# A change to a kernel

A Trainium2 kernel in Tile. Each change is traced through the code before it is run; then its result is given, and at the end why.

## The inputs

From the reference program:

~~~python
kernel_name = 'mk_prb_d1_jaxref_r8_c9dc63'
_drawn_inputs = setup_inputs
def setup_inputs(seed: int=0):
    np.random.seed(seed)
    _w = jnp.asarray
    def _L0_attn_setup():
        import jax, jax.numpy as jnp
        import numpy as np
        HEADS = 16
        SCALE = 8.0
        EPS = 1e-12
        def _l2norm(t):
            n = jnp.sqrt(jnp.sum(t * t, axis=-1, keepdims=True))
            return t / jnp.maximum(n, EPS)
        key = jax.random.key(seed)
        k0, k1, k2, k3, k4 = jax.random.split(key, 5)
        b, n, d = (1, 512, 128)
        w_scale = 1.0 / np.sqrt(d)
        return {'x': jax.random.normal(k0, (b, n, d), dtype=jnp.float32), 'Wq': jax.random.normal(k1, (d, d), dtype=jnp.float32) * w_scale, 'Wk': jax.random.normal(k2, (d, d), dtype=jnp.float32) * w_scale, 'Wv': jax.random.normal(k3, (d, d), dtype=jnp.float32) * w_scale, 'Wo': jax.random.normal(k4, (d, d), dtype=jnp.float32) * w_scale}
    _L0_attn_in = _L0_attn_setup()
    def _L0_ffn_setup():
        import jax, jax.numpy as jnp
        import numpy as np
        B, S, H, M, E, K = (4, 256, 128, 512, 8, 2)
        key = jax.random.key(seed)
        ks = jax.random.split(key, 6)
        x = jax.random.normal(ks[0], (B, S, H), dtype=jnp.float32)
        Wr = jax.random.normal(ks[1], (E, H), dtype=jnp.float32) * (1.0 / np.sqrt(H))
        W1 = jax.random.normal(ks[2], (E, M, H), dtype=jnp.float32) * np.sqrt(2.0 / (H + M))
        b1 = jax.random.normal(ks[3], (E, M), dtype=jnp.float32) * 1e-06
        W2 = jax.random.normal(ks[4], (E, H, M), dtype=jnp.float32) * np.sqrt(2.0 / (H + M))
        b2 = jax.random.normal(ks[5], (E, H), dtype=jnp.float32) * 1e-06
        return {'x': x, 'Wr': Wr, 'W1': W1, 'b1': b1, 'W2': W2, 'b2': b2}
    _L0_ffn_in = _L0_ffn_setup()
    _d = {'L0_attn_x': _L0_attn_in['x'], 'L0_attn_Wq': _L0_attn_in['Wq'], 'L0_attn_Wk': _L0_attn_in['Wk'], 'L0_attn_Wv': _L0_attn_in['Wv'], 'L0_attn_Wo': _L0_attn_in['Wo'], 'L0_ffn_Wr': _L0_ffn_in['Wr'], 'L0_ffn_W1': _L0_ffn_in['W1'], 'L0_ffn_b1': _L0_ffn_in['b1'], 'L0_ffn_W2': _L0_ffn_in['W2'], 'L0_ffn_b2': _L0_ffn_in['b2']}
    _x0 = _d['L0_attn_x']
    _d['L0_attn_x'] = jax.random.normal(jax.random.fold_in(jax.random.key(seed), 1), (16, 512, 128), dtype=_x0.dtype)
    del _x0
    return _d
def setup_inputs(seed=0):
    import zlib
    import numpy as np
    out = dict(_drawn_inputs(seed))
    spreads = {}
    factors = {}
    for name, (base, spread) in spreads.items():
        noise = np.random.default_rng([zlib.crc32(name.encode()), seed]).standard_normal(out[name].shape)
        drawn = base * np.exp(spread * noise) if base else spread * noise
        out[name] = jnp.asarray(drawn.astype(out[name].dtype))
    for name, factor in factors.items():
        out[name] = (out[name] * factor).astype(out[name].dtype)
    return out
~~~

## The kernel

This version passes the check below.

~~~python
from contextlib import ExitStack
from types import SimpleNamespace
import concourse.bass as bass
import concourse.tile as tile
from concourse import mybir
from concourse.bass import ts
from concourse.masks import make_identity
from concourse._compat import with_exitstack
F32 = mybir.dt.float32
I32 = mybir.dt.int32
AF = mybir.ActivationFunctionType
ALU = mybir.AluOpType
AX = mybir.AxisListType
PSUM = bass.MemoryType.PSUM
HEADS = 16
SCALE = 8.0
L2_EPS = 1e-12
LN_EPS = 1e-5
@with_exitstack
def attention_moe_kernel(
    ctx: ExitStack,
    tc: tile.TileContext,
    x: bass.AP,
    wq: bass.AP,
    wk: bass.AP,
    wv: bass.AP,
    wo: bass.AP,
    wrT: bass.AP,
    w1T: bass.AP,
    b1T: bass.AP,
    w2T: bass.AP,
    b2: bass.AP,
    out: bass.AP,
):
    nc = tc.nc
    B, S, D = x.shape
    E = wrT.shape[1]
    M = w1T.shape[2]
    P = 128
    NC = S // P
    NM = M // P
    DH = D // HEADS
    VW = 12
    TB = 32
    NQKV = 3 * D
    NG = 4
    GB = 4
    LAG = 2
    PAIR = 5
    PER = NG // 2 * PAIR
    T = B * S
    NT = B * NC
    BT = 2 * P
    NB = 2 * T // BT + E - 1
    NR = 3
    NFILL = -(-NB * BT // (P * NR))
    SLOTS = NFILL * P * NR
    ROW = D + 4
    FIRST = B - 3
    AHEAD = (FIRST - 1) // 2
    const = ctx.enter_context(tc.tile_pool(name="const", bufs=1))
    keep = ctx.enter_context(tc.tile_pool(name="keep", bufs=1))
    x_sb = []
    def load_x(b):
        t = keep.tile([P, NC, D], F32, tag=f"x{b}", name=f"x{b}")
        nc.sync.dma_start(t, x[b].rearrange("(c p) d -> p c d", p=P))
        x_sb.append(t)
    wall = const.tile([P, NQKV], F32, name="wall")
    wr_sb = const.tile([P, 32], F32, name="wr_sb")
    wo_sb = const.tile([P, D], F32, name="wo_sb")
    b1_sb = const.tile([P, E, NM], F32, name="b1_sb")
    nc.vector.memset(wr_sb, 0.0)
    nc.scalar.dma_start(wr_sb[:, :E], wrT)
    for n, w in enumerate((wq, wk, wv)):
        nc.scalar.dma_start(wall[:, n * D : (n + 1) * D], w)
    nc.scalar.dma_start(wo_sb, wo)
    nc.scalar.dma_start(b1_sb, b1T)
    for b in range(B):
        load_x(b)
    dram = ctx.enter_context(
        tc.tile_pool(name="dram", bufs=1, space=bass.MemoryType.DRAM)
    )
    slots = dram.tile([SLOTS, ROW], F32, name="slots")
    results = dram.tile([2 * T, D], F32, name="results")
    ident = const.tile([P, P], F32, name="ident")
    make_identity(nc, ident)
    hm4 = const.tile([P, NG, P // (NG * DH)], F32, name="hm4")
    nc.gpsimd.memset(hm4, 1.0)
    for sign, base in ((1, 0), (-1, DH - 1)):
        nc.gpsimd.affine_select(
            out=hm4,
            in_=hm4,
            compare_op=ALU.is_ge,
            fill=0.0,
            base=base,
            pattern=[[-sign * DH, NG], [-sign * NG * DH, P // (NG * DH)]],
            channel_multiplier=sign,
        )
    hmask = const.tile([P, NG], F32, name="hmask")
    nc.vector.tensor_reduce(hmask, hm4, AX.X, ALU.add)
    causal = const.tile([P, P], F32, name="causal")
    nc.gpsimd.memset(causal, 1.0)
    nc.gpsimd.affine_select(
        out=causal, in_=causal, compare_op=ALU.is_ge, fill=0.0, base=0,
        pattern=[[1, P]], channel_multiplier=-1,
    )
    tri = const.tile([P, E, E], F32, name="tri")
    nc.gpsimd.memset(tri, 1.0)
    nc.gpsimd.affine_select(
        out=tri,
        in_=tri,
        compare_op=ALU.is_gt,
        fill=0.0,
        base=0,
        pattern=[[1, E], [-1, E]],
        channel_multiplier=0,
    )
    xnT2 = [
        keep.tile([P, 2, S], F32, tag=f"xnT{b}", name=f"xnT{b}") for b in range(0, B, 2)
    ]
    xnT = [xnT2[b // 2][:, b % 2] for b in range(B)]
    pos = keep.tile([P, 2, NT], I32, name="pos")
    bexp = keep.tile([P, NB], F32, name="bexp")
    bexp_i = keep.tile([P, NB], I32, name="bexp_i")
    bias1 = keep.tile([P, NB, NM], F32, name="bias1")
    pool = lambda name, bufs, **kw: ctx.enter_context(
        tc.tile_pool(name=name, bufs=bufs, **kw)
    )
    p1 = pool("p1", 1)
    p2 = pool("p2", 2)
    sm = pool("sm", 2)
    exp_p = pool("exp_p", 4)
    ps_sim = pool("ps_sim", 3, space=PSUM)
    ps_av = pool("ps_av", 1, space=PSUM)
    ps_m = pool("ps_m", 1, space=PSUM)
    av = ps_av.tile([P, S], F32, name="av")
    nc.vector.memset(av, 0.0)
    def misc(name):
        return ps_m.tile([P, 512], F32, tag="misc", name=name)
    def SIM(name):
        return ps_sim.tile([P, 2, S], F32, tag="sim", name=name)[:, 0]
    vaugs = [
        p1.tile([P, NC, HEADS, VW], F32, tag=f"vaug{n}", name=f"vaug{n}") for n in range(2)
    ]
    rctx = ExitStack()
    rs = rctx.enter_context(tc.tile_pool(name="rs", bufs=1))
    rows_all = rs.tile([P, NT, ROW], F32, name="rows")
    rows = [rows_all[:, b * NC : (b + 1) * NC] for b in range(B)]
    lg = rs.tile([P, NT, E], F32, name="lg")
    wsel = rs.tile([P, 2, NT], F32, name="wsel")
    sels = [rs.tile([P, NT, E], F32, tag=f"sel{k}", name=f"sel{k}") for k in range(2)]
    st = rs.tile([P, NT, 6], F32, name="st")
    rstd = rs.tile([P, NT], F32, name="rstd")
    shift = rs.tile([P, NT], F32, name="shift")
    ones = rs.tile([P, P], F32, name="ones")
    upper = rs.tile([P, P], F32, name="upper")
    count_up = rs.tile([P, NB], I32, name="count_up")
    iota_b = rs.tile([P, NB], F32, name="iota_b")
    steps_bt = rs.tile([P, T // BT], F32, name="steps_bt")
    back_e = rs.tile([P, E], F32, name="back_e")
    def scratch(name, n):
        return rs.tile([P, NB * E], F32, tag="scratch", name=name, bufs=2)[:, :n]
    def stats(b):
        for c in range(NC):
            nc.vector.bn_stats(st[:, b * NC + c], x_sb[b][:, c])
    def newton(y, var, t, steps=3):
        for _ in range(steps):
            nc.vector.tensor_mul(t, y, y)
            nc.vector.tensor_mul(t, t, var)
            nc.vector.scalar_tensor_tensor(y, t, 1.5, y, ALU.add, ALU.mult)
    def guess(y, var):
        nc.vector.tensor_scalar(
            y.bitcast(I32), var.bitcast(I32), -0.5, float(0x5F3759DF), ALU.mult, ALU.add
        )
        nc.vector.tensor_single_scalar(var, var, -0.5, ALU.mult)
    def scales(b0, b1, root):
        cols = slice(b0 * NC, b1 * NC)
        n = (b1 - b0) * NC
        have = {}
        even, odd = st[:, cols, 1], st[:, cols, 4]
        def variance():
            dif = have["dif"] = sm.tile([P, n], F32, tag="dif", name=f"dif{b0}")
            var = have["var"] = sm.tile([P, n], F32, tag="var", name=f"var{b0}")
            nc.vector.tensor_sub(dif, even, odd)
            nc.vector.tensor_mul(var, dif, dif)
            nc.vector.scalar_tensor_tensor(
                var, var, D / 4.0, st[:, cols, 2], ALU.mult, ALU.add
            )
            nc.vector.tensor_add(var, var, st[:, cols, 5])
            nc.vector.tensor_scalar(var, var, 1.0 / D, LN_EPS, ALU.mult, ALU.add)
            if root:
                nc.scalar.activation(var, var, AF.Sqrt)
        def first():
            guess(rstd[:, cols], have["var"])
            newton(rstd[:, cols], have["var"], have["dif"], 1)
        def second():
            newton(rstd[:, cols], have["var"], have["dif"], 2)
        def shifts():
            if root:
                nc.vector.reciprocal(rstd[:, cols], have["var"])
            dif = have["dif"]
            nc.vector.tensor_add(dif, even, odd)
            nc.vector.scalar_tensor_tensor(
                shift[:, cols], dif, -0.5, rstd[:, cols], ALU.mult, ALU.mult
            )
        return [variance, shifts] if root else [variance, first, second, shifts]
    def normalise(b, engines):
        for c, engine in enumerate(engines):
            i = b * NC + c
            to, what = rows[b][:, c, :D], x_sb[b][:, c]
            by, less = rstd[:, i : i + 1], shift[:, i : i + 1]
            if engine is nc.scalar:
                nc.scalar.activation(to, what, AF.Identity, bias=less, scale=by)
            elif engine is nc.vector:
                nc.vector.tensor_scalar(to, what, by, less, ALU.mult, ALU.add)
            else:
                on_pool(nc.gpsimd.tensor_scalar, to, what, by, less, ALU.mult, ALU.add)
    def turn_x(b, bank, copy):
        for c in range(NC):
            nc.tensor.transpose(bank[:, ts(c, P)], rows[b][:, c, :D], ident)
        copy(xnT[b], bank)
    turned = {}
    def logits(b0):
        lt = misc(f"lt{b0}")
        for g in range(GB):
            nc.tensor.matmul(
                lt[32 * g : 32 * g + 32], wr_sb, xnT[b0 + g], start=True, stop=True
            )
        ltT = turned[b0] = scratch(f"ltT{b0}", S)
        nc.vector.tensor_copy(ltT, lt)
    def turn_logits(b0):
        ltT = turned.pop(b0)
        pt = misc(f"lg{b0}")
        for c in range(NC):
            nc.tensor.transpose(pt[:, ts(c, P)], ltT[:, ts(c, P)], ident)
        nc.vector.tensor_copy(
            lg[:, b0 * NC : (b0 + GB) * NC].rearrange("p (g c) e -> p c g e", g=GB),
            pt.rearrange("p (c g w) -> p c g w", g=GB, w=32)[:, :, :, :E],
        )
    def route():
        three = [P, NT, E]
        wide = lambda t: t.unsqueeze(2).to_broadcast(three)
        tops = [rs.tile([P, NT], F32, name=f"mx{k}") for k in range(2)]
        at = rs.tile([P, NT], F32, name="at")
        have = {}
        def per_expert(name):
            return scratch(name, NT * E).rearrange("p (n e) -> p n e", e=E)
        def best(k):
            seen = have["rest"] if k else lg
            nc.vector.tensor_reduce(tops[k], seen, AX.X, ALU.max)
            val = have["val"] = per_expert(f"val{k}")
            nc.vector.tensor_tensor(val, seen, wide(tops[k]), ALU.is_equal)
        def pick(k):
            val = have["val"]
            nc.vector.tensor_mul(val, val, back_e.unsqueeze(1).to_broadcast(three))
            nc.vector.tensor_reduce(at, val, AX.X, ALU.max)
        def mark(k):
            nc.vector.tensor_tensor(sels[k], have["val"], wide(at), ALU.is_equal)
            if not k:
                nc.vector.tensor_scalar(
                    rows_all[:, :, D + 1], at, -1.0, float(E), ALU.mult, ALU.add
                )
                rest = have["rest"] = per_expert("rest")
                nc.vector.scalar_tensor_tensor(
                    rest, sels[0], -3.0e38, lg, ALU.mult, ALU.add
                )
        def weights():
            pr = have["pr"] = per_expert("pr")
            nc.vector.tensor_sub(pr, lg, wide(tops[0]))
            for k in range(2):
                nc.vector.tensor_sub(wsel[:, k], tops[k], tops[0])
        def exps():
            nc.scalar.activation(have["pr"], have["pr"], AF.Exp)
            nc.scalar.activation(wsel, wsel, AF.Exp)
        def shares():
            sums = have["sums"] = rs.tile([P, NT], F32, name="sums")
            each = sums.unsqueeze(1).to_broadcast([P, 2, NT])
            nc.vector.tensor_reduce(sums, have["pr"], AX.X, ALU.add)
            nc.vector.reciprocal(sums, sums)
            nc.vector.tensor_mul(wsel, wsel, each)
        def gates():
            sums = have["sums"]
            nc.vector.tensor_add(sums, wsel[:, 0], wsel[:, 1])
            nc.vector.reciprocal(sums, sums)
            nc.vector.tensor_mul(rows_all[:, :, D + 2], wsel[:, 0], sums)
            nc.vector.tensor_sub(wsel[:, 1], wsel[:, 1], wsel[:, 0])
            nc.vector.tensor_mul(rows_all[:, :, D + 3], wsel[:, 1], sums)
        picks = [lambda f=f, k=k: f(k) for k in range(2) for f in (best, pick, mark)]
        return picks + [weights, exps, shares, gates]
    def place():
        have = {}
        def per_expert(name, n=NT):
            return scratch(name, n * E).rearrange("p (n e) -> p n e", e=E)
        def new(name, shape):
            return rs.tile(shape, F32, tag=name, name=name)
        def taken():
            both = have["both"] = per_expert("both")
            nc.vector.tensor_add(both, sels[0], sels[1])
        def count():
            counted = misc("counted")
            cnt = have["cnt"] = new("cnt", [NT, E])
            for e in range(E):
                nc.tensor.matmul(
                    counted[:NT, e : e + 1], have["both"][:, :, e], ones[:, 0:1],
                    start=True, stop=True,
                )
            nc.vector.tensor_copy(cnt, counted[:NT, :E])
        def total():
            total = misc("total")
            nc.tensor.matmul(total[:, :E], ones[:NT], have["cnt"], start=True, stop=True)
            tot = have["tot"] = new("tot", [P, E])
            nc.vector.tensor_copy(tot, total[:, :E])
        def starts():
            many = T // BT
            more = scratch("more", E * many).rearrange("p (e n) -> p e n", n=many)
            nblk, start, end = (new(n, [P, E]) for n in ("nblk", "start", "end"))
            nc.vector.tensor_tensor(
                more,
                have["tot"].unsqueeze(2).to_broadcast([P, E, many]),
                steps_bt.unsqueeze(1).to_broadcast([P, E, many]),
                ALU.is_gt,
            )
            nc.vector.tensor_reduce(nblk, more, AX.X, ALU.add)
            sq = new("sq", [P, E, E])
            nc.vector.tensor_mul(sq, tri, nblk.unsqueeze(1).to_broadcast([P, E, E]))
            nc.vector.tensor_reduce(start, sq, AX.X, ALU.add)
            nc.vector.tensor_add(end, start, nblk)
            nc.vector.tensor_single_scalar(start, start, float(BT), ALU.mult)
            have.update(start=start, end=end)
        def earlier():
            have["early"] = per_expert("early")[:NT]
            nc.vector.tensor_mul(
                have["early"],
                have["cnt"].unsqueeze(1).to_broadcast([NT, NT, E]),
                upper[:NT, :NT].unsqueeze(2).to_broadcast([NT, NT, E]),
            )
        def slot():
            ahead = misc("ahead").rearrange("p (n e) -> p n e", e=E)
            nc.tensor.matmul(ahead, upper, have["both"], start=True, stop=False)
            nc.tensor.matmul(ahead, ones[:NT], have["early"], start=False, stop=True)
            have["slot"] = per_expert("slot")
            nc.vector.tensor_add(
                have["slot"], ahead,
                have["start"].unsqueeze(1).to_broadcast([P, NT, E]),
            )
        def choose(k):
            mine = per_expert(f"mine{k}")
            at = new("slot_k", [P, NT])
            nc.vector.tensor_mul(mine, have["slot"], sels[k])
            nc.vector.tensor_reduce(at, mine, AX.X, ALU.add)
            nc.vector.tensor_copy(pos[:, k], at)
            if k:
                sends.extend(
                    lambda k=k, i=i: send(k, i) for i in range(NT) for k in range(2)
                )
        def ended():
            past = have["past"] = per_expert("past", NB)
            nc.vector.tensor_tensor(
                past,
                iota_b.unsqueeze(2).to_broadcast([P, NB, E]),
                have["end"].unsqueeze(1).to_broadcast([P, NB, E]),
                ALU.is_ge,
            )
        def owners():
            nc.vector.tensor_reduce(bexp, have["past"], AX.X, ALU.add)
            nc.vector.tensor_scalar_min(bexp, bexp, float(E - 1))
            nc.vector.tensor_copy(bexp_i, bexp)
        def own():
            have["own"] = per_expert("own", NB)
            nc.vector.tensor_tensor(
                have["own"],
                bexp.unsqueeze(2).to_broadcast([P, NB, E]),
                iota_b[:, :E].unsqueeze(1).to_broadcast([P, NB, E]),
                ALU.is_equal,
            )
        def bias(m):
            have["part"] = per_expert(f"part_m{m}", NB)
            nc.vector.tensor_mul(
                have["part"], have["own"],
                b1_sb[:, :, m].unsqueeze(1).to_broadcast([P, NB, E]),
            )
        def biased(m):
            nc.vector.tensor_reduce(bias1[:, :, m], have["part"], AX.X, ALU.add)
        return [
            taken, count, total, starts, earlier, slot, lambda: choose(0), lambda: choose(1)
        ], [ended, owners, own] + [
            lambda f=f, m=m: f(m) for m in range(NM) for f in (bias, biased)
        ]
    sends = []
    issued = [None, []]
    def on_pool(op, *args, sent=False, **kw):
        with ExitStack() as order:
            if issued[0] is not None:
                order.enter_context(tc.issue_after(issued[0].ins))
            if not sent:
                for dma in issued[1]:
                    order.enter_context(tc.issue_after(dma.ins))
            ins = op(*args, **kw)
        if sent:
            issued[1].append(ins)
        else:
            issued[:] = [ins, []]
        return ins
    def send(k, i):
        dma = on_pool(
            nc.gpsimd.indirect_dma_start,
            slots[:, :],
            bass.IndirectOffsetOnAxis(ap=pos[:, k, i : i + 1], axis=0),
            rows[i // NC][:, i % NC],
            None,
            sent=True,
        )
        apart(dma, "sent")
    def apart(ins, group):
        tc.declare_no_dep(ins.ins, group=group, reason="rows of their own")
        tc.add_to_no_dep_group(group, ins.ins)
    W1, W2, W3 = P, 2 * P, 3 * P
    stages, sums_of = [], []
    for r in range(0, NG, 2):
        stages += [
            ((r, 0, 0),), ((r, 1, 0), (r, 3, W3)), ((r, 2, 0), (r + 1, 2, W2)),
            ((r + 1, 0, 0),), ((r + 1, 1, 0), (r + 1, 3, W3)),
        ]
        n = len(stages) - PAIR
        sums_of += [
            ((n, 0),), ((n + 1, 0), (n + 1, 1)), ((n + 2, 0),),
            ((n + 3, 0), (n + 2, 1)), ((n + 4, 0), (n + 4, 1)),
        ]
    live, plan = {}, {}
    ON_DVE = (1, 4, 5, 6, 8, 9)
    def at_stage(t, step):
        plan.setdefault(t, []).append(step)
    def prep(b):
        t0 = PER * b
        s = live[b] = {}
        vaug = s["vaug"] = vaugs[b % 2]
        def proj(c, bank=misc):
            if not c:
                s["qkv"] = p2.tile([P, NC, NQKV], F32, tag="qkv", name=f"qkv{b}")
            pp = bank(f"proj{b}_{c}")
            nc.tensor.matmul(
                pp[:, :NQKV], xnT[b][:, ts(c, P)], wall, start=True, stop=True
            )
            nc.scalar.copy(s["qkv"][:, c], pp[:, :NQKV])
        heads = lambda t: t.rearrange("p c (h d) -> p c h d", d=DH)
        def squares(c):
            if not c:
                s["qkn"] = p1.tile([P, NC, 2 * D], F32, tag="qkn", name=f"qkn{b}")
            qk = s["qkv"][:, c, : 2 * D]
            on_pool(nc.gpsimd.tensor_mul, s["qkn"][:, c], qk, qk)
        def values(c):
            on_pool(
                nc.gpsimd.tensor_copy,
                vaug[:, c : c + 2, :, 0:DH],
                heads(s["qkv"][:, c : c + 2, 2 * D : 3 * D]),
            )
        n = NC * 2 * HEADS
        def sums():
            s["ss"] = sm.tile([P, n], F32, tag="ss", name=f"ss{b}", bufs=1)
            nc.vector.tensor_reduce(
                s["ss"].rearrange("p (c h) -> p c h", c=NC), heads(s["qkn"]), AX.X, ALU.add
            )
        def root_now(meanwhile):
            s["rn"] = sm.tile([P, n], F32, tag="rn", name=f"rn{b}", bufs=1)
            nc.vector.tensor_scalar_max(s["ss"], s["ss"], L2_EPS * L2_EPS)
            nc.scalar.activation(s["ss"], s["ss"], AF.Sqrt)
            meanwhile()
            nc.vector.reciprocal(s["rn"], s["ss"])
        def root_start():
            s["rn"] = sm.tile([P, n], F32, tag="rn", name=f"rn{b}", bufs=1)
            nc.vector.tensor_scalar_max(s["ss"], s["ss"], L2_EPS * L2_EPS)
            guess(s["rn"], s["ss"])
        def root_step():
            t = sm.tile([P, n], F32, tag="t", name=f"t{b}")
            newton(s["rn"], s["ss"], t, 1)
        def scale():
            nc.vector.tensor_mul(
                heads(s["qkn"]),
                heads(s["qkv"][:, :, : 2 * D]),
                s["rn"].rearrange("p (c h) -> p c h", c=NC).unsqueeze(3).to_broadcast(
                    [P, NC, 2 * HEADS, DH]
                ),
            )
        def turn_q():
            pt = misc(f"qt{b}")
            for c in range(NC):
                nc.tensor.transpose(pt[:, ts(c, P)], s["qkn"][:, c, :D], ident)
            s["qT"] = p2.tile([P, S], F32, tag="qT", name=f"qT{b}")
            nc.vector.tensor_copy(s["qT"], pt)
        def turn_k(bank=misc):
            pt = bank(f"kt{b}")
            for c in range(NC):
                nc.tensor.transpose(pt[:, ts(c, P)], s["qkn"][:, c, D:], ident)
            s["kr"] = p1.tile([P, S], F32, tag="turned", name=f"kr{b}")
            nc.vector.tensor_copy(s["kr"], pt)
        def alone(r):
            if not r:
                s["kT"] = p2.tile([P, NG, S], F32, tag="kT", name=f"kT{b}")
            nc.vector.tensor_scalar_mul(s["kT"][:, r], s["kr"], hmask[:, r : r + 1])
        if not b:
            return SimpleNamespace(
                proj=proj, squares=squares, values=values, sums=sums, root_now=root_now,
                scale=scale, turn_q=turn_q, turn_k=turn_k, alone=alone,
            )
        times = (-18, -17, -14, -11) if b > 1 else (-11, -11, -10, -9)
        for c, t in enumerate(times):
            at_stage(t0 + t, lambda c=c: proj(c, SIM if t0 + t < 0 and c else misc))
        for t, step in (
            (-11, lambda: squares(0)), (-11, lambda: squares(1)),
            (-10 + (b == 1), lambda: squares(2)), (-9 + (b == 1), lambda: squares(3)),
            (-8, lambda: values(0)),
            (-7, lambda: values(2)), (-7, sums), (-7, root_start), (-7, root_step),
            (-6, root_step), (-5, root_step), (-4, scale), (-3, turn_q), (-2, turn_k),
            (-2, lambda: alone(0)), (-1, lambda: alone(1)), (0, lambda: alone(2)),
            (1, lambda: alone(3)),
        ):
            at_stage(t0 + t, step)
    def scores(b, n):
        s = live[b]
        halves = [
            ps_sim.tile([P, 2, S], F32, tag="sim", name=f"sim{b}_{n}_{h}")
            for h in range(2)
        ]
        for r, j, col in stages[n]:
            for g in range(NG):
                group = slice(32 * g, 32 * g + 32)
                nc.tensor.matmul(
                    halves[g // 2][:, g % 2, col : col + (NC - j) * P],
                    s["kT"][group, r, ts(j, P)],
                    s["qT"][group, j * P :],
                    start=True,
                    stop=True,
                )
        ex = s[n] = exp_p.tile([P, NG, S], F32, tag="ex", name=f"ex{b}_{n}")
        for h, half in enumerate(halves):
            nc.scalar.activation(ex[:, 2 * h : 2 * h + 2], half, AF.Exp, scale=SCALE)
        cols = [col for _, _, col in stages[n]]
        step = (cols[-1] - cols[0] or S) // P
        diag = ex.rearrange("p g (j q) -> p g j q", q=P)[:, :, ::step]
        busy = router or b >= FIRST
        if not busy and n in ON_DVE:
            masks.append(diag)
            return
        apart = len(cols) == 1 or step == 3
        for part in [diag[:, :, i] for i in range(len(cols))] if apart else [diag]:
            on_pool(
                nc.gpsimd.affine_select,
                out=part, in_=part, compare_op=ALU.is_ge, fill=0.0, base=0,
                pattern=[[0, NG], [1, P]] if apart else [[0, NG], [0, 2], [1, P]],
                channel_multiplier=-1,
            )
    def mask(diag):
        shape = [P, NG, diag.shape[2], P]
        nc.vector.tensor_mul(
            diag, diag, causal.unsqueeze(1).unsqueeze(1).to_broadcast(shape)
        )
    def weigh(b, n):
        s = live[b]
        last = n % PAIR in (2, 4)
        for i, (m, part) in enumerate(sums_of[n]):
            r, j, col = stages[m][part]
            for g in range(NG):
                nc.tensor.matmul(
                    av[32 * g : 32 * g + VW, j * P :],
                    s["vaug"][:, j, NG * g + r],
                    s[m][:, g, col : col + (NC - j) * P],
                    start=(j == 0),
                    stop=last and i == len(sums_of[n]) - 1,
                )
        if last:
            if not r:
                s["mid"] = p1.tile([P, NG, S], F32, tag="mid", name=f"mid{b}")
            nc.vector.transpose(s["mid"][:, r], av)
    NB32 = S // TB
    def finish(b):
        t0 = PER * b + PER + LAG
        s = live[b]
        cols = lambda t: t.rearrange("p r (c v) -> p r c v", v=TB)
        def product(r0, r1):
            if not r0:
                s["den"] = sm.tile([P, NG, NB32], F32, tag="den", name=f"den{b}", bufs=1)
                s["o"] = p1.tile([P, NB32, NG, DH], F32, tag="o", name=f"o{b}")
            den, mid = s["den"][:, r0:r1], cols(s["mid"])[:, r0:r1]
            nc.vector.reciprocal(den, mid[:, :, :, DH])
            nc.vector.tensor_mul(
                s["o"][:, :, r0:r1],
                mid[:, :, :, :DH].rearrange("p r c d -> p c r d"),
                den.rearrange("p r c -> p c r").unsqueeze(3).to_broadcast(
                    [P, NB32, r1 - r0, DH]
                ),
            )
        def turn():
            s["oT"] = p1.tile([P, S], F32, tag="turned", name=f"oT{b}")
            nc.vector.transpose(s["oT"], s["o"].rearrange("p c r d -> p (c r d)"))
        def wout():
            po = misc(f"po{b}")
            for c in range(NC):
                nc.tensor.matmul(
                    po[:, ts(c, P)], s["oT"][:, ts(c, P)], wo_sb, start=True, stop=True
                )
            xb = x_sb[b].rearrange("p c d -> p (c d)")
            nc.vector.tensor_add(xb, po, xb)
            store(b)
            del live[b]
        if b == B - 1:
            at_stage(t0 - PAIR, lambda: product(0, 2))
            at_stage(t0 - 1, lambda: product(2, NG))
        else:
            at_stage(t0 - 1, lambda: product(0, NG))
        for n, step in ((0, turn), (2, wout)):
            at_stage(t0 + n, step)
        if b >= FIRST:
            late.append((t0 - PER, b))
    ep, late = {}, []
    def fetch(i):
        e = nc.sync.value_load(bexp_i[0:1, i : i + 1], min_val=0, max_val=E - 1)
        xg = ep["w_p"].tile([P, 2, ROW], F32, tag="xg", name=f"xg{i}")
        both = xnT2[i % AHEAD]
        w1, w2 = both[:, 0], both[:, 1].rearrange("p (m d) -> p m d", d=D)
        bb = ep["w_p"].tile([P, D], F32, tag="bb", name=f"bb{i}")
        nc.sync.dma_start(
            xg, slots[i * BT : (i + 1) * BT].rearrange("(c p) w -> p c w", p=P)
        )
        nc.sync.dma_start(w1, w1T[:, bass.ds(e, 1)].rearrange("p a m -> p (a m)"))
        nc.sync.dma_start(
            both[:, 1], w2T[:, bass.ds(e, 1)].rearrange("p a m d -> p (a m d)")
        )
        nc.sync.dma_start(bb, b2[bass.ds(e, 1)].to_broadcast([P, D]))
        return dict(xg=xg, w1=w1, w2=w2, bb=bb)
    def turn_rows(i, s):
        pt = misc(f"xgt{i}")
        for c in range(2):
            nc.tensor.transpose(pt[:, ts(c, P)], s["xg"][:, c, :D], ident)
        s["xgT"] = ep["g_p"].tile([P, BT], F32, tag="xgT", name=f"xgT{i}")
        nc.vector.tensor_copy(s["xgT"], pt[:, :BT])
        s["to"] = ep["y_p"].tile([P, 2], I32, tag="to", name=f"to{i}")
        nc.vector.scalar_tensor_tensor(
            s["to"], s["xg"][:, :, D + 1], bexp[:, i : i + 1], s["xg"][:, :, D],
            ALU.not_equal, ALU.add,
        )
        s["gate"] = ep["y_p"].tile([P, 2], F32, tag="gate", name=f"gate{i}")
        nc.vector.scalar_tensor_tensor(
            s["gate"], s["xg"][:, :, D + 1], bexp[:, i : i + 1], s["xg"][:, :, D + 3],
            ALU.not_equal, ALU.mult,
        )
        nc.vector.tensor_add(s["gate"], s["gate"], s["xg"][:, :, D + 2])
    def hidden(i, s):
        half = ps_sim.tile([P, 2, S], F32, tag="sim", name=f"ph{i}")
        ph = half.rearrange("p a (b s) -> p (a b) s", s=BT)
        for m in range(NM):
            nc.tensor.matmul(ph[:, m], s["w1"][:, ts(m, P)], s["xgT"], start=True, stop=True)
        s["gT"] = ep["g_p"].tile([P, NM, BT], F32, tag="gT", name=f"gT{i}")
        for m in range(NM):
            nc.scalar.activation(
                s["gT"][:, m], ph[:, m], AF.Gelu, bias=bias1[:, i, m : m + 1]
            )
    def mix(i, s):
        py = av.rearrange("p (c d) -> p c d", d=D)
        for c in range(2):
            for m in range(NM):
                nc.tensor.matmul(
                    py[:, c], s["gT"][:, m, ts(c, P)], s["w2"][:, m],
                    start=(m == 0), stop=(m == NM - 1),
                )
        y = ep["y_p"].tile([P, 2, D], F32, tag="y", name=f"y{i}")
        nc.vector.tensor_add(
            y, py[:, :2], s["bb"].unsqueeze(1).to_broadcast([P, 2, D])
        )
        nc.vector.tensor_mul(y, y, s["gate"].unsqueeze(2).to_broadcast([P, 2, D]))
        for c in range(2):
            apart(
                nc.gpsimd.indirect_dma_start(
                    results[:, :],
                    bass.IndirectOffsetOnAxis(ap=s["to"][:, c : c + 1], axis=0),
                    y[:, c],
                    None,
                    bounds_check=2 * T - 1,
                    oob_is_err=False,
                ),
                "results",
            )
    got = []
    def first_blocks():
        for name, bufs in (("w_p", AHEAD), ("g_p", 2), ("y_p", 6)):
            ep[name] = ctx.enter_context(tc.tile_pool(name=name, bufs=bufs))
        for i in range(AHEAD - 1):
            got.append(fetch(i))
        turn_rows(0, got[0])
    def experts():
        for i in range(NB):
            hidden(i, got[i])
            if i == NB - 1:
                scores(FIRST, 0)
                pending.append((FIRST, 0))
            else:
                turn_rows(i + 1, got[i + 1])
            if i < LAG:
                weigh(*pending.pop(0))
            else:
                mix(i - 1, got[i - 1])
            if i == LAG - 1:
                for n in range(LAG - 1):
                    mix(n, got[n])
            if i % 6 == 5:
                for step in plan.pop(PER * FIRST + i // 6, []):
                    step()
            n = i + AHEAD - 1
            if n < NB:
                got.append(fetch(n))
        mix(NB - 1, got[NB - 1])
        late[:0] = [(PER * FIRST + 3, n) for n in range(FIRST)]
        bring(0)
    brought = {}
    def bring(b):
        yt = ep["g_p"].tile([P, NC, 2, D], F32, tag="yt", name=f"yt{b}")
        nc.sync.dma_start(
            yt,
            results[2 * S * b : 2 * S * (b + 1)].rearrange(
                "(c p k) d -> p c k d", p=P, k=2
            ),
        )
        brought[b] = yt
    ready = set()
    def combine(b):
        if b + 1 < B:
            bring(b + 1)
        yt = brought.pop(b)
        for k in range(2):
            nc.vector.tensor_add(x_sb[b], x_sb[b], yt[:, :, k])
        store(b)
    def store(b):
        if b in ready:
            nc.sync.dma_start(out[b].rearrange("(c p) d -> p c d", p=P), x_sb[b])
        ready.add(b)
    ctx.enter_context(
        tc.manual_schedule(
            engines={
                mybir.EngineType.PE, mybir.EngineType.SP,
                mybir.EngineType.DVE, mybir.EngineType.Activation,
            }
        )
    )
    nc.gpsimd.memset(ones, 1.0)
    nc.gpsimd.affine_select(
        out=upper, in_=ones, compare_op=ALU.is_gt, fill=0.0, base=0,
        pattern=[[1, P]], channel_multiplier=-1,
    )
    stats(0)
    for step in scales(0, 1, True):
        step()
    def counting(out, n, first, step, per_partition):
        nc.gpsimd.iota(
            count_up[:, :n], pattern=[[step, n]], base=first,
            channel_multiplier=per_partition,
        )
        nc.vector.tensor_copy(out, count_up[:, :n])
    fill = scratch("fill", NR * ROW).rearrange("p (r w) -> p r w", w=ROW)
    nc.gpsimd.memset(fill, 0.0)
    nc.gpsimd.memset(fill[:, :, D : D + 1], float(2 * T))
    for k in range(NFILL):
        nc.sync.dma_start(
            slots[k * P * NR : (k + 1) * P * NR].rearrange("(p r) w -> p r w", r=NR),
            fill,
        )
    for t in vaugs:
        nc.gpsimd.memset(t, 0.0)
        nc.gpsimd.memset(t[:, :, :, DH : DH + 1], 1.0)
    ACT, POOL, DVE = nc.scalar, nc.gpsimd, nc.vector
    zero = prep(0)
    normalise(0, (ACT, ACT, DVE, DVE))
    turn_x(0, SIM("xnt0"), nc.scalar.copy)
    for b in range(1, 4):
        stats(b)
    variance, shifts = scales(1, 4, True)
    for c in range(NC):
        zero.proj(c, SIM if c else misc)
        zero.squares(c)
        if c == 1:
            variance()
            stats(4)
            shifts()
    normalise(1, (ACT,) * NC)
    stats(5)
    stats(6)
    zero.values(0)
    zero.values(2)
    normalise(3, (POOL,) * NC)
    zero.sums()
    zero.root_now(lambda: stats(7))
    turn_x(1, SIM("xnt1"), nc.scalar.copy)
    normalise(2, (ACT,) * NC)
    turn_x(2, SIM("xnt2"), nc.scalar.copy)
    zero.scale()
    variance, shifts = scales(4, 8, True)
    variance()
    nc.scalar.activation(hm4[:, 0, 0:1], hm4[:, 0, 0:1], AF.Exp)
    zero.turn_q()
    zero.turn_k(SIM)
    zero.alone(0)
    zero.alone(1)
    shifts()
    normalise(4, (POOL,) * NC)
    for t in range(3):
        at_stage(t, lambda t=t: normalise(5 + t, (ACT, POOL, POOL, POOL)))
    at_stage(0, lambda: zero.alone(2))
    at_stage(1, lambda: zero.alone(3))
    def numbers():
        counting(rows_all[:, :, D], NT, 0, 2 * P, 2)
        counting(iota_b, NB, 0, 1, 0)
        counting(steps_bt, T // BT, 0, BT, 0)
        counting(back_e, E, E, -1, 0)
    def turn(b):
        turn_x(b, misc(f"xnt{b}"), nc.vector.tensor_copy)
    side = []
    for t, step, b in (
        (0, turn, 3), (0, turn, 4), (1, turn, 5), (2, turn, 6), (3, turn, 7), (0, logits, 0),
        (0, turn_logits, 0), (0, logits, 4), (6, turn, 8), (0, turn_logits, 4),
        (7, turn, 9), (8, turn, 10), (9, turn, 11), (0, logits, 8), (0, turn_logits, 8),
        (13, turn, 12), (14, turn, 13), (15, turn, 14), (16, turn, 15), (0, logits, 12),
        (0, turn_logits, 12),
    ):
        side.append((t, lambda step=step, b=b: step(b)))
    feed = [[lambda b=b: stats(b), lambda b=b: stats(b + 1)] for b in range(8, 12, 2)]
    for b0 in (8, 12):
        variance, first, second, shifts = scales(b0, b0 + 4, False)
        feed += [[variance], [first], [second, shifts]]
        for b in range(b0, b0 + 4):
            part = [lambda b=b: normalise(b, (ACT, POOL, POOL, POOL))]
            feed.append(part + ([lambda b=b: stats(b + 4)] if b0 == 8 else []))
    for t, steps in enumerate(feed):
        for step in steps:
            at_stage(t, step)
    at_stage(len(feed), numbers)
    (places, later) = place()
    routing = route() + places
    router = []
    for t, steps in (
        (22, (0,)), (25, (1,)), (26, (2,)), (27, (3, 4)), (28, (5,)), (29, (6,)),
        (30, (7, 10)), (32, (8, 11)), (35, (9,)), (36, (12,)), (37, (13,)), (38, (14,)),
        (39, (15,)), (40, (16,)), (41, (17,)),
    ):
        router += [(t, routing[n]) for n in steps]
    assert len(router) == len(routing)
    pending, masks = [], []
    def stage(t, b, n):
        due_masks = masks[:]
        del masks[:]
        if b is not None:
            for _ in range(2 if t % PER in (1, 4, 6, 8, 9) else 1):
                if sends:
                    sends.pop(0)()
            if (b, n) != (FIRST, 0):
                scores(b, n)
                pending.append((b, n))
        beside(t)
        for diag in due_masks:
            mask(diag)
        if b is None or len(pending) > LAG:
            weigh(*pending.pop(0))
        due(t)
        if t > 1 and t % PER in (0, 1, 5):
            beside(t)
    def beside(t):
        if side and side[0][0] <= t:
            side.pop(0)[1]()
    def due(t):
        for step in plan.pop(t, []):
            step()
        while router and router[0][0] <= t:
            assert not side
            router.pop(0)[1]()
        if later and not router and t % PER in (3, 6, 8, 9):
            later.pop(0)()
        if late and late[0][0] <= t and t % 3:
            combine(late.pop(0)[1])
    prep(1)
    for step in plan.pop(-1):
        step()
    for b in range(B):
        if b + 2 < B:
            prep(b + 2)
        finish(b)
        if b == FIRST:
            while sends:
                sends.pop(0)()
            rctx.close()
            for diag in masks:
                mask(diag)
            del masks[:]
            first_blocks()
            experts()
        for n in range(PER):
            stage(PER * b + n, b, n)
    t = PER * B
    while pending:
        stage(t, None, None)
        t += 1
    while plan or late:
        due(t)
        t += 1
def kernel(**inputs):
    import numpy as np
    import concourse.bacc as bacc
    from concourse.bass_utils import run_bass_kernel_spmd
    P = 128
    w1 = np.asarray(inputs["L0_ffn_W1"])
    w2 = np.asarray(inputs["L0_ffn_W2"])
    b1 = np.asarray(inputs["L0_ffn_b1"])
    E, M, D = w1.shape
    laid_out = {
        "x": inputs["L0_attn_x"],
        "wq": inputs["L0_attn_Wq"],
        "wk": inputs["L0_attn_Wk"],
        "wv": inputs["L0_attn_Wv"],
        "wo": inputs["L0_attn_Wo"],
        "wrT": np.asarray(inputs["L0_ffn_Wr"]).T,
        "w1T": w1.transpose(2, 0, 1),
        "b1T": b1.reshape(E, M // P, P).transpose(2, 0, 1),
        "w2T": w2.reshape(E, D, M // P, P).transpose(3, 0, 2, 1),
        "b2": inputs["L0_ffn_b2"],
    }
    nc = bacc.Bacc("TRN2", target_bir_lowering=False, num_devices=1)
    arrays, args = {}, []
    for name, a in laid_out.items():
        a = np.ascontiguousarray(a)
        arrays[f"in_{name}_dram"] = a
        args.append(
            nc.dram_tensor(
                f"in_{name}_dram", a.shape, mybir.dt.from_np(a.dtype), kind="ExternalInput"
            ).ap()
        )
    shape = np.asarray(inputs["L0_attn_x"]).shape
    args.append(nc.dram_tensor("out_0_dram", shape, F32, kind="ExternalOutput").ap())
    with tile.TileContext(nc) as tc:
        attention_moe_kernel(tc, *args)
    r = run_bass_kernel_spmd(nc, [arrays], core_ids=[0])
    return r.results[0]["out_0_dram"]
~~~

## The check

Each version is built for the chip and then run in the instruction-level simulator with its race detector on. The run must end, and the outputs must be finite and agree with the reference within bounds. A version can fail by a data race, a semaphore race, a deadlock, NaN or inf, wrong values, a read of memory that it has not written, or a refusal by the build. The simulator fills memory that was never written with NaN and refuses most reads of bytes that still belong to an earlier tile. Tile gives a tile its slot at its first write; tiles of one tag take their slots in the order in which the code first writes them, while other ready work may be reordered; a deadlock over slots is found when the kernel is built. The race detector takes semaphore waits and drains, with what follows from them, as order. Queue order serves between TensorE's matmuls and transposes, except in the row-tile case below; on another engine it does not order a compute instruction's write after an earlier compute instruction's read, whatever the distance. It also counts as data races, when nothing orders them, two engines on one PSUM bank and 32-partition quadrant, reads included; two matmuls from different row tiles of one tiling mode into one bank and quadrant; and two Pool instructions in which different Q7 cores both read or both write the same 16 partitions, the cores being counted from each operand's start partition. A wait on an engine's compute instruction covers its earlier compute instructions. Most reads of SBUF or PSUM bytes last written under another tensor's name are refused, padding included.

## Change 1, to the kernel above

~~~diff
--- before.py
+++ after.py
@@ -139,9 +139,11 @@
         return ps_m.tile([P, 512], F32, tag="misc", name=name)
     def SIM(name):
         return ps_sim.tile([P, 2, S], F32, tag="sim", name=name)[:, 0]
-    vaugs = [
-        p1.tile([P, NC, HEADS, VW], F32, tag=f"vaug{n}", name=f"vaug{n}") for n in range(2)
-    ]
+    VAUG = [P, NC, HEADS, VW], F32
+    vaugs = [p1.tile(*VAUG, tag=f"vaug{n}", name=f"vaug{n}") for n in range(2)]
+    def blank(t):
+        nc.gpsimd.memset(t, 0.0)
+        nc.gpsimd.memset(t[:, :, :, DH : DH + 1], 1.0)
     rctx = ExitStack()
     rs = rctx.enter_context(tc.tile_pool(name="rs", bufs=1))
     rows_all = rs.tile([P, NT, ROW], F32, name="rows")
@@ -426,14 +428,14 @@
             ((n, 0),), ((n + 1, 0), (n + 1, 1)), ((n + 2, 0),),
             ((n + 3, 0), (n + 2, 1)), ((n + 4, 0), (n + 4, 1)),
         ]
-    live, plan = {}, {}
+    live, plan, between = {}, {}, []
     ON_DVE = (1, 4, 5, 6, 8, 9)
     def at_stage(t, step):
         plan.setdefault(t, []).append(step)
     def prep(b):
         t0 = PER * b
         s = live[b] = {}
-        vaug = s["vaug"] = vaugs[b % 2]
+        last = b == B - 1
         def proj(c, bank=misc):
             if not c:
                 s["qkv"] = p2.tile([P, NC, NQKV], F32, tag="qkv", name=f"qkv{b}")
@@ -449,9 +451,13 @@
             qk = s["qkv"][:, c, : 2 * D]
             on_pool(nc.gpsimd.tensor_mul, s["qkn"][:, c], qk, qk)
         def values(c):
+            if not c:
+                s["vaug"] = ep["last"].tile(*VAUG, name="vaug2") if last else vaugs[b % 2]
+                if last:
+                    blank(s["vaug"])
             on_pool(
                 nc.gpsimd.tensor_copy,
-                vaug[:, c : c + 2, :, 0:DH],
+                s["vaug"][:, c : c + 2, :, 0:DH],
                 heads(s["qkv"][:, c : c + 2, 2 * D : 3 * D]),
             )
         n = NC * 2 * HEADS
@@ -485,7 +491,9 @@
             pt = misc(f"qt{b}")
             for c in range(NC):
                 nc.tensor.transpose(pt[:, ts(c, P)], s["qkn"][:, c, :D], ident)
-            s["qT"] = p2.tile([P, S], F32, tag="qT", name=f"qT{b}")
+            s["qT"] = (ep["last"] if last else p2).tile(
+                [P, S], F32, tag="qT", name=f"qT{b}"
+            )
             nc.vector.tensor_copy(s["qT"], pt)
         def turn_k(bank=misc):
             pt = bank(f"kt{b}")
@@ -495,13 +503,27 @@
             nc.vector.tensor_copy(s["kr"], pt)
         def alone(r):
             if not r:
-                s["kT"] = p2.tile([P, NG, S], F32, tag="kT", name=f"kT{b}")
-            nc.vector.tensor_scalar_mul(s["kT"][:, r], s["kr"], hmask[:, r : r + 1])
+                kT = None if last else p2.tile([P, NG, S], F32, tag="kT", name=f"kT{b}")
+                s["kT"] = [
+                    xnT2[-2 + r // 2][:, r % 2] if last else kT[:, r] for r in range(NG)
+                ]
+            nc.vector.tensor_scalar_mul(s["kT"][r], s["kr"], hmask[:, r : r + 1])
         if not b:
             return SimpleNamespace(
                 proj=proj, squares=squares, values=values, sums=sums, root_now=root_now,
                 scale=scale, turn_q=turn_q, turn_k=turn_k, alone=alone,
             )
+        if last:
+            for steps in (
+                [lambda: proj(0)], [lambda: proj(1)], [lambda: proj(2)], [lambda: proj(3)],
+                [lambda: squares(0), lambda: squares(1)],
+                [lambda: squares(2), lambda: squares(3)],
+                [lambda: values(0), lambda: values(2)], [sums, root_start, root_step],
+                [root_step, root_step], [scale], [turn_q], [turn_k, lambda: alone(0)],
+                [lambda: alone(1)], [lambda: alone(2)], [lambda: alone(3)],
+            ):
+                between.append(steps)
+            return
         times = (-18, -17, -14, -11) if b > 1 else (-11, -11, -10, -9)
         for c, t in enumerate(times):
             at_stage(t0 + t, lambda c=c: proj(c, SIM if t0 + t < 0 and c else misc))
@@ -512,7 +534,7 @@
             (-7, lambda: values(2)), (-7, sums), (-7, root_start), (-7, root_step),
             (-6, root_step), (-5, root_step), (-4, scale), (-3, turn_q), (-2, turn_k),
             (-2, lambda: alone(0)), (-1, lambda: alone(1)), (0, lambda: alone(2)),
-            (1, lambda: alone(3)),
+            (b != B - 2, lambda: alone(3)),
         ):
             at_stage(t0 + t, step)
     def scores(b, n):
@@ -526,7 +548,7 @@
                 group = slice(32 * g, 32 * g + 32)
                 nc.tensor.matmul(
                     halves[g // 2][:, g % 2, col : col + (NC - j) * P],
-                    s["kT"][group, r, ts(j, P)],
+                    s["kT"][r][group, ts(j, P)],
                     s["qT"][group, j * P :],
                     start=True,
                     stop=True,
@@ -537,23 +559,23 @@
         cols = [col for _, _, col in stages[n]]
         step = (cols[-1] - cols[0] or S) // P
         diag = ex.rearrange("p g (j q) -> p g j q", q=P)[:, :, ::step]
-        busy = router or b >= FIRST
-        if not busy and n in ON_DVE:
-            masks.append(diag)
+        masks.append((diag, n in ON_DVE and not router and b < FIRST, step == 3))
+    def mask(diag, on_dve, apart):
+        many = diag.shape[2]
+        if on_dve:
+            nc.vector.tensor_mul(
+                diag, diag,
+                causal.unsqueeze(1).unsqueeze(1).to_broadcast([P, NG, many, P]),
+            )
             return
-        apart = len(cols) == 1 or step == 3
-        for part in [diag[:, :, i] for i in range(len(cols))] if apart else [diag]:
+        apart = apart or many == 1
+        for part in [diag[:, :, i] for i in range(many)] if apart else [diag]:
             on_pool(
                 nc.gpsimd.affine_select,
                 out=part, in_=part, compare_op=ALU.is_ge, fill=0.0, base=0,
                 pattern=[[0, NG], [1, P]] if apart else [[0, NG], [0, 2], [1, P]],
                 channel_multiplier=-1,
             )
-    def mask(diag):
-        shape = [P, NG, diag.shape[2], P]
-        nc.vector.tensor_mul(
-            diag, diag, causal.unsqueeze(1).unsqueeze(1).to_broadcast(shape)
-        )
     def weigh(b, n):
         s = live[b]
         last = n % PAIR in (2, 4)
@@ -681,7 +703,8 @@
             )
     got = []
     def first_blocks():
-        for name, bufs in (("w_p", AHEAD), ("g_p", 2), ("y_p", 6)):
+        between[:0] = [plan.pop(PER * FIRST + n, []) for n in range(PER + 1)]
+        for name, bufs in (("w_p", AHEAD), ("g_p", 2), ("y_p", 6), ("last", 1)):
             ep[name] = ctx.enter_context(tc.tile_pool(name=name, bufs=bufs))
         for i in range(AHEAD - 1):
             got.append(fetch(i))
@@ -701,14 +724,15 @@
             if i == LAG - 1:
                 for n in range(LAG - 1):
                     mix(n, got[n])
-            if i % 6 == 5:
-                for step in plan.pop(PER * FIRST + i // 6, []):
+            if i % 2 and i > 4 and between:
+                for step in between.pop(0):
                     step()
             n = i + AHEAD - 1
             if n < NB:
                 got.append(fetch(n))
         mix(NB - 1, got[NB - 1])
-        late[:0] = [(PER * FIRST + 3, n) for n in range(FIRST)]
+        assert not between
+        late[:0] = [(PER * FIRST + PAIR, n) for n in range(FIRST)]
         bring(0)
     brought = {}
     def bring(b):
@@ -763,8 +787,7 @@
             fill,
         )
     for t in vaugs:
-        nc.gpsimd.memset(t, 0.0)
-        nc.gpsimd.memset(t[:, :, :, DH : DH + 1], 1.0)
+        blank(t)
     ACT, POOL, DVE = nc.scalar, nc.gpsimd, nc.vector
     zero = prep(0)
     normalise(0, (ACT, ACT, DVE, DVE))
@@ -811,15 +834,16 @@
         counting(back_e, E, E, -1, 0)
     def turn(b):
         turn_x(b, misc(f"xnt{b}"), nc.vector.tensor_copy)
-    side = []
-    for t, step, b in (
-        (0, turn, 3), (0, turn, 4), (1, turn, 5), (2, turn, 6), (3, turn, 7), (0, logits, 0),
-        (0, turn_logits, 0), (0, logits, 4), (6, turn, 8), (0, turn_logits, 4),
-        (7, turn, 9), (8, turn, 10), (9, turn, 11), (0, logits, 8), (0, turn_logits, 8),
-        (13, turn, 12), (14, turn, 13), (15, turn, 14), (16, turn, 15), (0, logits, 12),
-        (0, turn_logits, 12),
-    ):
-        side.append((t, lambda step=step, b=b: step(b)))
+    side = [
+        (t, lambda step=step, b=b: step(b))
+        for t, step, b in (
+            (0, turn, 3), (1, turn, 4), (2, turn, 5), (3, turn, 6), (4, turn, 7),
+            (4.5, logits, 0), (5, turn_logits, 0), (5.5, logits, 4), (6, turn_logits, 4),
+            (7, turn, 8), (8, turn, 9), (9, turn, 10), (10, turn, 11), (10.5, logits, 8),
+            (11, turn_logits, 8), (13, turn, 12), (14, turn, 13), (15, turn, 14),
+            (16, turn, 15), (17, logits, 12), (18, turn_logits, 12),
+        )
+    ]
     feed = [[lambda b=b: stats(b), lambda b=b: stats(b + 1)] for b in range(8, 12, 2)]
     for b0 in (8, 12):
         variance, first, second, shifts = scales(b0, b0 + 4, False)
@@ -835,9 +859,9 @@
     routing = route() + places
     router = []
     for t, steps in (
-        (22, (0,)), (25, (1,)), (26, (2,)), (27, (3, 4)), (28, (5,)), (29, (6,)),
-        (30, (7, 10)), (32, (8, 11)), (35, (9,)), (36, (12,)), (37, (13,)), (38, (14,)),
-        (39, (15,)), (40, (16,)), (41, (17,)),
+        (19, (0,)), (20, (1, 2)), (22, (3,)), (25, (4,)), (26, (5,)), (27, (6,)),
+        (28, (7, 10)), (29, (8,)), (30, (9, 11)), (32, (12,)), (35, (13,)), (36, (14,)),
+        (37, (15,)), (38, (16,)), (39, (17,)),
     ):
         router += [(t, routing[n]) for n in steps]
     assert len(router) == len(routing)
@@ -846,22 +870,21 @@
         due_masks = masks[:]
         del masks[:]
         if b is not None:
-            for _ in range(2 if t % PER in (1, 4, 6, 8, 9) else 1):
+            for _ in range(2 if t % PER in (1, 4, 5, 6, 8) else 1):
                 if sends:
                     sends.pop(0)()
             if (b, n) != (FIRST, 0):
                 scores(b, n)
                 pending.append((b, n))
         beside(t)
-        for diag in due_masks:
-            mask(diag)
+        for args in due_masks:
+            mask(*args)
         if b is None or len(pending) > LAG:
             weigh(*pending.pop(0))
         due(t)
-        if t > 1 and t % PER in (0, 1, 5):
-            beside(t)
+        beside(t + 0.5)
     def beside(t):
-        if side and side[0][0] <= t:
+        if side and side[0][0] == t:
             side.pop(0)[1]()
     def due(t):
         for step in plan.pop(t, []):
@@ -871,7 +894,7 @@
             router.pop(0)[1]()
         if later and not router and t % PER in (3, 6, 8, 9):
             later.pop(0)()
-        if late and late[0][0] <= t and t % 3:
+        if late and late[0][0] <= t and t % PAIR != 1:
             combine(late.pop(0)[1])
     prep(1)
     for step in plan.pop(-1):
@@ -884,8 +907,8 @@
             while sends:
                 sends.pop(0)()
             rctx.close()
-            for diag in masks:
-                mask(diag)
+            for args in masks:
+                mask(*args)
             del masks[:]
             first_blocks()
             experts()
~~~

### Trace

1. Hunks in order.
- `VAUG` and `blank`: the two `vaugs` tiles as before, memsets moved into a helper.
- `between`: new list. `last = b == B - 1`, true for b=15.
- `values`: picks `s["vaug"]`; b=15 gets `vaug2` in pool "last".
- `turn_q`: b=15 takes qT from "last". `alone`: `s["kT"]` becomes a list; b=15 uses halves of `xnT2[-2]`, `xnT2[-1]`.
- prep(15) fills `between` with 15 step lists; alone(3) of b=14 moves to t0.
- `scores`: kT indexing; masks queued. `mask` now does both engines.
- `first_blocks`, `experts`: plan entries 130..140 go into `between`, popped at odd i>4. Late threshold 135.
- `side` on exact times, `router` earlier, sends stages changed, combine condition `t % PAIR != 1`.

2. Python forms. `VAUG = [P, NC, HEADS, VW], F32` is a tuple, so `tile(*VAUG, name=...)` gets shape and dtype. A name without a tag also serves `mx0` and `mx1`, both live in a pool with bufs=1. In `alone`, `kT[:, r]` is not evaluated when kT is None, and the comprehension's r does not leak. Nothing fails here.

3. Counts. B=16, FIRST=13, AHEAD=6, NB=64+7=71. `between` holds 11+15=26 lists. Odd i from 5 to 69 gives 33 pops; the last list goes at i=55. `assert not between` holds. prep(15) is called at b=13 before `first_blocks`, so its lists exist, and the 130..140 lists are put in front.

4. Is anything popped from 130..140 too early or missed? prep(13): alone(2) at 130, alone(3) at 131. prep(14): squares(2) at 130, squares(3) at 131, values 132/133, scale 136, turn_q 137, turn_k 138, alone 139..140; alone(3) at `b != B - 2` = 0, hence 140. finish(12): product 131, turn 132, wout 134. finish(13) starts at 141 and stays. Product(12) runs at i=7; `weigh(*pending.pop(0))` for (12,8) and (12,9) ran at i=0,1. values(14) runs at i=9 and i=11 into `vaugs[0]`, whose last batch 12 readers are those same weighs. Nothing is early.

5. Could b=15 hit a slot that never frees? qkv has two slots: 13's readers ended by stage 126, so qkv15 takes that one. qkn has one: 14's last reader is turn_k(14), list 8, while squares(15) is list 15. The "turned" tag has one: oT12 ends at list 4, kr14 lives in lists 8..10, kr15 in lists 22..25 (i=49..55), oT13 comes at 142. ss and rn follow the same sequence. kT has two slots, held by 13 and 14; kT14 is first written at list 8, after batch 12's scores ended at 129. qT likewise, with 15's outside p2. No slot wait points forward in the code.

6. kT15 in xnT2. `-2 + r // 2` gives tiles 6,6,7,7 and `r % 2` the halves, which are xnT[12..15]. Fetch uses `xnT2[i % AHEAD]`, tiles 0..5, so no weights land there. xnT[15] is read by proj(15), lists 11..14, before alone(3) overwrites it in list 25. proj(12..14) and all logits are traced earlier. Each half is wholly written under its own name before scores(15,·). Slices `s["kT"][r][group, ts(j, P)]` keep the row tiles and [32,128] shape of before. Closed by the order of the lists.

7. vaug2. `blank` memsets all of it, then column DH, then `tensor_copy` writes 0:DH. These are Pool instructions over 128 partitions, each core on its own 16, and Tile tracks their overlap. The memsets are outside `on_pool`'s chain, but the copy depends on the first of them by data.

8. Space. Pools w_p 6×1568=9408, g_p 2×9216=18432, y_p about 6.3 KB, last 3072+2048=5120: about 39 KB. They stand where rs was after `rctx.close()`. rs holds 33792 for rows alone, plus lg 2048, sels 4096, scratch 4544, st 1536, ones and upper 1024 and smaller tiles: above 47 KB. The peak stays at the rs phase, which has not grown.

9. Masks delayed by one stage: can a weigh read an unmasked ex? At stage t, masks of t-1 come before weigh(t-2). weigh(n) reads only ex of m≤n, for example `((n + 3, 0), (n + 2, 1))` in place n+3. Stage 129's masks are applied before `first_blocks`. scores(13,0) at i=70 queues one, which stage 130 applies. Stage 160 masks (15,9), and 161 weighs it. ex(t-4) is last read by weigh(t-3) at stage t-1, before ex(t) is written, so four slots suffice. The affine patterns: one block gives `many == 1`, step 3 is split, step 2 uses the pair pattern; the same three cases as before.

10. `side` by equality: could an item be skipped and block the list? Stage t calls t and t+0.5. The times 0,1,2,3,4,4.5,5,5.5,6,7..10,10.5,11,13..16,17,18 all match and increase. Router starts at 19, so `assert not side` holds.

11. Rows written before the turns? normalise(5,6,7) sit in due(0,1,2), turns at 2,3,4. normalise(8..11) in due(5..8), turns at 7..10. normalise(12..15) in due(12..15), turns at 13..16, each after the preceding stage's due. logits(0) at 4.5, logits(4) at 5.5, logits(8) at 10.5, logits(12) at 17 all follow their four turns. The earliest proj of b=4 is stage 22. Nothing reads unwritten rows.

12. Router. Entries sum to 18, equal to 10+8. `numbers` at 16 writes back_e before pick at 20. Trace order is 0..7,10,8,9,11..17: gates follow shares, count follows taken, total follows count. Scratch allocations keep their order val0, rest, val1, pr, both, more, early. pr's last reader, shares, is at 29, before more at 35, so no slot wait is new. `ended` may fire at 39 straight after choose(1); `end` exists since 35, and mine1 is already finished on DVE.

13. Sends: 128 are queued at 39; stages 40..129 pop 15 per ten, 135 in all, with a flush afterwards. Columns D..D+3 are written at 16, 20 and 30, before the first send.

14. Late. Entries 0..12 run from 135, skipping 136, 141, 146; entry 12 falls at 150. Batch 13 follows at 152, after wout at 144. Each `combine` finds its `brought` entry because bring(0) runs in `experts` and each later batch's bring(b+1) runs in the `combine` before. For 14, combine at 153 comes before wout at 154; both add in place and the second one stores. The final loop drains both lists.

15. Weighing. No fault was found. The riskiest new access is alone(r) of batch 15 writing over xnT[12..15]; it is closed by the lists that put all four proj(15) steps first and by `i % AHEAD` never reaching tiles 6 and 7. What remains is builder behaviour around the new pool and the unchained memsets. The forecast is a pass.

Verdict before the run: it passes the check (chance of passing: 87 in 100).

### Result

The version passed the check.

## Why change 1 passed

A near version deadlocked:

~~~text
DeadlockException: Deadlock detected!
Tile kr15_7335 (needed by I-7336, InstTensorCopy from kernel.py::503) is waiting for a slot of tag 'turned' of pool 'p1' (bufs=1); all of that tag's slots are held by kr14_5819.
Tile xgt51_7363 (needed by I-7364, InstMatmult from kernel.py::655) is waiting for a slot of tag 'misc' of pool 'ps_m' (bufs=1); all of that tag's slots are held by kt15_7330.
If the tiles on a line above must be live at the same time, raise bufs= for their tag or give some of them another tag.
  line 957, in kernel: with tile.TileContext(nc) as tc:
~~~

From that version to this one:

~~~diff
--- before.py
+++ after.py
@@ -535,5 +535,5 @@
             (-6, root_step), (-5, root_step), (-4, scale), (-3, turn_q), (-2, turn_k),
             (-2, lambda: alone(0)), (-1, lambda: alone(1)), (0, lambda: alone(2)),
-            (1, lambda: alone(3)),
+            (b != B - 2, lambda: alone(3)),
         ):
             at_stage(t0 + t, step)
~~~

The easiest place to break is the single slot of tag `turned` in pool `p1`. `kr14` takes it at stage 138 and keeps it until its last reader, `alone(3)` of batch 14.

This change moves batch 15's preparation into the expert loop. List 22 of `between`, run at i=49, calls `turn_k` and allocates `kr15`. Only stages 130 to 140 go into that loop, by `for n in range(PER + 1)`. The line `(b != B - 2, lambda: alone(3))` gives 0 for b=14, so the read lands at 140, list 10, i=25, and `kr14` is freed before `kr15` needs the slot.

The near version has `(1, lambda: alone(3))`, hence stage 141, which the code writes only after `experts()`. The message shows the result: `kr15` waits for `turned`, held by `kr14`, so the copy out of `kt15` cannot run. `kt15` then keeps the only `misc` bank, and `xgt51`, written at i=50, waits for it. That the later `alone(3)` stays stuck behind this in the hand-ordered queues is likely; the message names only the slots.

The rule, that a one-slot tag needs the old tile's last reader ahead of the new tile's first write when both stand in one hand-ordered queue, comes from the check's text and the message, with the kernel's `manual_schedule`.

The trace in hindsight. The forecast was right. Steps 4 and 5 decided it: step 4 puts `alone(3)` of batch 14 at 140, and step 5 sets `kr14` in lists 8 to 10 against `kr15` in lists 22 to 25. Recounted: list 10 runs at i=25, list 22 at i=49, and 26 lists fit in 33 pops. One detail of step 4 is off: `alone(0)` of batch 14 is at 138, in the list of `turn_k`, not at 139 or later, which changes nothing in its conclusion. Step 15 ranks the writes over `xnT[12..15]` as riskiest, while the near run shows that the `turned` slot was the tighter place. The pass settles step 15's doubts about the new pool and the unchained memsets as far as the checker goes. It says nothing about the chip.

To carry over. When one batch's preparation is moved ahead of later stages in a hand-ordered schedule, list for each one-slot tag the previous tile's last reader, and check that it is moved ahead of the new tile's first write too.
